# Two gated cross-attention layers with routed GELU and lookup-weight feed-forward blocks

A Trainium2 kernel in raw Bass, and a series of changes to it. Each change is traced through the code, then its result is given.

The kernel handles 16 batch elements as 8 pairs. The generator `steps` yields named steps, and each of the five engines walks the same list and issues only its own part of each step. Pass `i` holds the attention and routed feed-forward of layer 0 for pair `i`, the load of pair `i + 1`, the layer-1 attention of pair `i - 1` and the layer-1 feed-forward of pair `i - 2`; `program` runs these passes as an unrolled prologue, a `Fori` loop and an unrolled epilogue. Buffers such as `x1`, `x2`, `x3`, `prod`, `rs` and `oh` are named without a pair index, so each pair overwrites what the previous pair left. Order comes from semaphores that count finished instructions over all pairs, and most waits compute their count from the pair number, between engines and also between two instructions of one engine.

## The inputs

The reference program's inputs, by name, type and shape:

~~~text
x: float32 [16, 128, 256]
ctx_2048: float32 [16, 128, 256]
mask_Bx1x2048_fk1: float32 [16, 1, 256]
g_xattn: float32 [2]
g_ffn: float32 [2]
L0_xattn_Wq: float32 [128, 128]
L0_xattn_bq: float32 [128]
L0_xattn_Wk: float32 [128, 128]
L0_xattn_bk: float32 [128]
L0_xattn_Wv: float32 [128, 128]
L0_xattn_bv: float32 [128]
L0_ffn_w_r: float32 [256]
L0_ffn_b_r: float32 []
L0_ffn_w1: float32 [256, 1024]
L0_ffn_b1: float32 [1024]
L0_ffn_w2: float32 [1024, 256]
L0_ffn_b2: float32 [256]
L1_xattn_gamma: float32 []
L1_ffn_lut: float32 [16]
L1_ffn_gate_idx: int32 [688, 256]
L1_ffn_up_idx: int32 [688, 256]
L1_ffn_down_idx: int32 [256, 688]
~~~

## The kernel

This version passes the check below. Parts that the changes do not touch are left out, as marked.

~~~python
from contextlib import ExitStack
import numpy as np
import concourse.bass as bass
from concourse import mybir
F32 = mybir.dt.float32
F32R = mybir.dt.float32r
I32 = mybir.dt.int32
U32 = mybir.dt.uint32
ALU = mybir.AluOpType
ACT = mybir.ActivationFunctionType
AX = mybir.AxisListType
B, C, T = 16, 128, 256
NB = 2
NP = B // NB
N = NB * T
DF, FC = 1024, 8
INTER, OC = 688, 6
OM = [min(128, INTER - 128 * o) for o in range(OC)]
KEEP = 64
LUT = 16
EPS = 1e-5
NEG = 1e6
GELU_C = float(np.sqrt(2.0 / np.pi))
class Layer:
    def __init__(self, heads, masked):
        self.H = heads
        self.DH = 128 // heads
        self.HPG = 32 // self.DH
        self.NG = 4
        self.SHIFT = 98 if masked else 96
        self.KE = self.SHIFT + 2 * self.HPG
        self.U = heads * NB
        self.NT = heads // 4
        self.scale = 1.0 / float(np.sqrt(self.DH))
L0 = Layer(16, True)
L1 = Layer(8, False)
NEG0 = NEG / L0.scale
NEG_HI = float(np.round(NEG0 / 2048) * 2048)
NEG_LO = NEG0 - NEG_HI
def lim(count):
    return min(count, NP) if isinstance(count, int) else count
def wait(eng, sem, value):
    if isinstance(value, int) and value <= 0:
        return
    eng.wait_ge(sem, value)
def settle(eng, passed):
    eng.sem_inc(passed, 1)
def flamingo_kernel(nc, a, out):
    with ExitStack() as ctx:
        def sb(name, shape, dt=F32):
            return ctx.enter_context(nc.sbuf_tensor(name, shape, dt))
        def ps(name):
            return ctx.enter_context(nc.psum_tensor(name, [128, 512], F32))
        def sem(name):
            return ctx.enter_context(nc.semaphore(name))
# ... lines 56 to 68 left out
        wu = sb("wu", [128, 2, INTER])
        wd = sb("wd", [128, OC, T])
        lut = sb("lut", [128, LUT], U32)
        lutx = sb("lutx", [128, LUT // 2], U32)
# ... lines 73 to 94 left out
        QT = [sb(f"QT{i}", [128, L.NG, N], F32R) for i, L in enumerate((L0, L1))]
        KM = [sb(f"KM{i}", [128, L.H, N], F32R) for i, L in enumerate((L0, L1))]
        V = [sb(f"V{i}", [128, 2 * NB, L.H, 32]) for i, L in enumerate((L0, L1))]
        mx = sb("mx", [128, NB, 2, L0.H])
        PR = 8
        P = sb("P", [128, PR, 512])
        OG = sb("OG", [128, 2, 512])
# ... lines 102 to 111 left out
        arena = sb("arena", [128, 2816])
        h1 = arena[:, 0:1536].rearrange("p (o n) -> p o n", o=OC)
        xT = arena[:, 1536:2048].rearrange("p (d n) -> p d n", d=2)
        th = arena[:, 2048:2560].rearrange("p (k n) -> p k n", k=2)
        ga1 = arena[:, 2560:2816]
        CH = 384
# ... lines 118 to 137 left out
        oc = [[sem(f"oc{i}{j}") for j in range(2)] for i in range(2)]
        rc, dv, om, xo = ([sem(f"{n}{i}") for i in range(2)] for n in ("rc", "dv", "om", "xo"))
        rt, rtp, rr, set_v = sem("rt"), sem("rtp"), sem("rr"), sem("set_v")
        xsp, xsc, hp, hz = sem("xsp"), sem("xsc"), sem("hp"), sem("hz")
        g_sq, g_in, g_th, g_h = sem("g_sq"), sem("g_in"), sem("g_th"), sem("g_h")
        yp, yc, x2q, x2p, x2c = (sem(n) for n in ("yp", "yc", "x2q", "x2p", "x2c"))
        xtp, xtc, gup, s_th, s_ga, s_h1 = (sem(n) for n in ("xtp", "xtc", "gup", "s_th", "s_ga", "s_h1"))
        passed_sp, passed_dve, passed_pool = sem("passed_sp"), sem("passed_dve"), sem("passed_pool")
        dnp, x4c, stored = sem("dnp"), sem("x4c"), sem("stored")
        NASM = [3 * L0.NG + 3 * L0.H + 3, 3 * L1.NG + 3 * L1.H]
        NCD = [2 * L0.H, 2 * L1.H]
        def f32(ap):
            return ap.bitcast(F32)
        block = ctx.enter_context(nc.Block())
        def unit(k):
            return 4 * (k // 8) + k % 4, k // 4 % 2
        LKC = 19
        LKN = LKC * 12
        def lookup_chunk(c):
            if c < 8:
                w = (wg, wu)[c // 4]
                return w[:, :, :].rearrange("p d n -> p (d n)"), (c % 4) * 344, 344
            return wd[:, :, :].rearrange("p o n -> p (o n)"), (c - 8) * 384, 384
        def steps(i, m0=True, e0=True, f0=True, m1=True, f1=True):
            q, r, nx = i - 1, i - 2, i + 1
            if m0:
                yield "load", nx, 0
            if m1:
                yield "norm1", q, 0
                yield "split1", q, 0
                yield "assemble1", q, 0
            if f1:
                yield "norm3", r, 0
                yield "turn3", r, 0
                yield "up3", r, 0
            if m1:
                yield "values1", q, 0
            if f1:
                yield "up3", r, 1
            lut_at = {} if f1 else {0: {8: 2, 20: 3}, 1: {8: 6, 20: 7}, -1: {0: 0}}.get(i, {})
            lut_at2 = {} if f1 else {0: {10: 4, 24: 5}, 1: {4: 8, 10: 9, 17: 10, 24: 11}, -1: {0: 1}}.get(i, {})
            for n in range(L0.U):
                if n in lut_at:
                    yield "lookup", 0, lut_at[n]
                if m0 and n == 4:
                    yield "norm0", nx, 0
                    yield "project0", nx, 0
                if e0:
                    yield "exp0", i, n
                if e0 and n % 4 == 2 and n >= 6:
                    yield "pv0", i, (n - 6) // 4
                    if n % 8 == 6 and n >= 14:
                        yield "out0", i, (n - 14) // 8
                if f1 and n % 6 == 3 and n < 24:
                    yield "up3", r, 2 + n // 6
                if m1 and 12 <= n < 28:
                    yield "max1", q, n - 12
                if f1 and n == 28:
                    yield "down3", r, 0
                if m1 and n == 28:
                    yield "shift1", q, 0
            if e0:
                yield "pv0", i, L0.U // 4 - 1
                yield "out0", i, L0.NT - 1
            if m0:
                yield "assemble0", nx, 0
                yield "values0", nx, 0
            for n in range(6):
                if m1:
                    yield "exp1", q, n
            for n in range(L0.U):
                if n in lut_at2:
                    yield "lookup", 0, lut_at2[n]
                if n == 1 and e0:
                    yield "resid0", i, 0
                if n == 1 and m0:
                    yield "keep0", nx, 0
                if n == 1 and f0:
                    yield "route", i, 0
                if m0:
                    yield "max0", nx, n
                if m1 and n % 3 == 0 and n < 30:
                    u = 6 + n // 3
                    yield "exp1", q, u
                    if u % 4 == 2:
                        yield "pv1", q, (u - 6) // 4
                        if u == 14:
                            yield "out1", q, 0
                if f0:
                    if n == 5:
                        yield "rank", i, 0
                    if n == 9:
                        yield "pick", i, 0
                    if n in (12, 14):
                        yield "up2", i, (n - 12) // 2
                    if n == 15:
                        yield "gelu", i, 0
                    if n == 24:
                        yield "down2", i, 0
                    if n == 27:
                        yield "spread", i, 0
                if n == 28 and m1:
                    yield "pv1", q, L1.U // 4 - 1
                    yield "out1", q, 1
            if m0:
                yield "shift0", nx, 0
            if m1:
                yield "resid1", q, 0
            if f0:
                yield "add2", i, 0
        def program(eng, step):
            for i in (-1, 0, 1):
                for name, p, k in steps(i, m0=True, e0=i >= 0, f0=i >= 0, m1=i >= 1, f1=False):
                    step(name, p, k)
            with eng.Fori(2, NP - 1) as i:
                for name, p, k in steps(i):
                    step(name, p, k)
            for i in (NP - 1, NP, NP + 1):
                for name, p, k in steps(i, m0=False, e0=i < NP, f0=i < NP, m1=i <= NP, f1=True):
                    step(name, p, k)
        def layer(name):
            i = int(name[-1])
            return i, (L0, L1)[i]
        @block.sync
        def _(sp):
            def rows(ap):
                return ap.rearrange("(a d) -> a d", a=1)
            def sp_wait(sem_, value):
                wait(sp, sem_, value)
                if not isinstance(value, int):
                    settle(sp, passed_sp)
            def inputs0(p):
                sp_wait(xcp, p)
                sp_wait(s_vp, p)
                sp_wait(plv, p)
                sp_wait(pm, 3 * p)
                sp_wait(pl0, 6 * p)
                pair = bass.ds(p * NB, NB)
                sp.dma_start(xin[:, :, :], a["x"][pair].rearrange("b c t -> c b t")).then_inc(ld_in, 16)
                sp.dma_start(ctx0[:, :, :], a["ctx_2048"][pair].rearrange("b c t -> c b t")).then_inc(ld_in, 16)
                sp.dma_start(mrA[:, :, :].rearrange("p b t -> p (b t)"),
                             a["mrow"][bass.ds(p, 1), :].to_broadcast([128, N])).then_inc(ld_in, 16)
                sp.dma_start(mc[:, :], a["mcol"][bass.ds(p, 1)].rearrange("a p k -> (a p) k")).then_inc(ld_in, 16)
            def context1(p):
                sp_wait(pl1, 4 * p)
                sp_wait(v1p, p)
                sp.dma_start(ctx1[:, :, :], a["ctx_2048"][bass.ds(p * NB, NB)].rearrange("b c t -> c b t")).then_inc(ld_c1, 16)
            def target_mask(p):
                sp_wait(om[0], p)
                sp.dma_start(mrB[:, :, :].rearrange("p b t -> p (b t)"),
                             a["mrow"][bass.ds(p, 1), :].to_broadcast([128, N])).then_inc(ld_mb, 16)
            for dst, src in ((ident, a["ident"]), (wq, a["wqT"]), (wk, a["wkT"]), (wv, a["wvT"]), (bqk, a["bqk"])):
                sp.dma_start(dst[:, :], src).then_inc(ld_w, 16)
            sp.dma_start(bv[:, :], rows(a["L0_xattn_bv"]).to_broadcast([128, 128])).then_inc(ld_w, 16)
            sp.dma_start(gts[:, :], a["gts"].to_broadcast([128, 5])).then_inc(ld_w, 16)
            sp.dma_start(tril[:, :], a["tril"]).then_inc(ld_b, 16)
            sp.dma_start(iota[:, :], a["iota"].to_broadcast([128, KEEP])).then_inc(ld_b, 16)
            sp.dma_start(wr[:, :], rows(a["L0_ffn_w_r"]).to_broadcast([128, T])).then_inc(ld_b, 16)
            sp.dma_start(br[:, :], a["br"].to_broadcast([128, 1])).then_inc(ld_b, 16)
            sp.dma_start(lut[:, :], rows(a["L1_ffn_lut"]).to_broadcast([128, LUT]).bitcast(U32)).then_inc(ld_b, 16)
            sp.dma_start(wg[:, :, :].bitcast(I32), a["gate_i"]).then_inc(ld_i, 16)
            sp.dma_start(wu[:, :, :].bitcast(I32), a["up_i"]).then_inc(ld_i, 16)
            sp.dma_start(wd[:, :, :].bitcast(I32), a["down_i"]).then_inc(ld_i, 16)
            sp_wait(set_z, 5)
# ... lines 302 to 309 left out
            def step(name, p, k):
                if name in ("assemble0", "assemble1"):
                    i, L = layer(name)
                    sp_wait((pl0, pl1)[i], (6, 4)[i] * (p + 1))
                    sp_wait(sc[i], L.U * p)
                    for j, src in enumerate((qh, qh, ql)):
                        for G in range(L.NG):
                            sp.dma_start(f32(QT[i][32 * j:32 * j + 32, G, :]),
                                         f32(src[32 * G:32 * G + 32, :])).then_inc(asm[i], 16)
                    for j, src in enumerate((kh, kl, kh)):
                        for h in range(L.H):
                            r = 32 * j + L.DH * (h % L.HPG)
                            sp.dma_start(f32(KM[i][r:r + L.DH, h, :]),
                                         f32(src[L.DH * h:L.DH * h + L.DH, :])).then_inc(asm[i], 16)
                    if i == 0:
                        sp_wait(pm, 3 * (p + 1))
                        sp.dma_start(f32(QT[0][96:98, :, :]),
                                     f32(mt[:, :]).unsqueeze(1).to_broadcast([2, L.NG, N])).then_inc(asm[0], 16)
                        for j, src in enumerate((ngh, ngl)):
                            sp.dma_start(f32(KM[0][96 + j:97 + j, :, :]),
                                         f32(src[:, :]).unsqueeze(1).to_broadcast([1, L.H, N])).then_inc(asm[0], 16)
                elif name in ("shift0", "shift1"):
                    i, L = layer(name)
                    sp_wait(cl[i], p + 1)
                    for j, src in enumerate((chi, clo)):
                        for h in range(L.H):
                            r = L.SHIFT + 2 * (h % L.HPG) + j
                            sp.dma_start(f32(QT[i][r:r + 1, h // L.HPG, :]), f32(src[h:h + 1, :])).then_inc(cd[i], 16)
                elif name in ("out0", "out1"):
                    i, L = layer(name)
                    sp_wait(og[i], L.NT * p + k + 1)
                    if k == 0 and i == 0:
                        sp_wait(xo[1], p - 1)
                        sp_wait(xo[0], p)
                    if k == 0 and i == 1:
                        sp_wait(xo[0], lim(p + 2))
                    for g in range(4):
                        r = L.DH * (4 * k + g)
                        for dst, q in ((Oc, 0), (Dc, L.DH)):
                            sp.dma_start(dst[r:r + L.DH, :],
                                         OG[32 * g + q:32 * g + q + L.DH, k % 2, :]).then_inc(oc[i][k % 2], 16)
                elif name == "load":
                    inputs0(p)
                elif name == "keep0":
                    target_mask(p)
                elif name == "route":
                    context1(p)
                elif name == "down3":
                    sp_wait(x4c, p + 1)
                    sp.dma_start(out[bass.ds(p * NB, NB)].rearrange("b c t -> c b t"), xnf1[:, :, :]).then_inc(stored, 16)
            program(sp, step)
            sp.wait_ge(stored, 16 * NP)
        @block.tensor
        def _(pe):
            def mm(o, l, r, start=True, stop=True):
                return nc.tensor.matmul(o, l, r, start=start, stop=stop, skip_group_check=True)
            def step(name, p, k):
                if name == "project0":
# ... lines 368 to 458 left out
                elif name == "rank":
                    wait(pe, rt, 12 * p + 6)
                    wait(pe, x4c, p - 1)
                    wait(pe, x2c, p)
                    for b in range(NB):
                        last = nc.tensor.transpose(pf[:, 128 * b:128 * b + 128], sbc[:, b, :], ident[:, :])
                    last.then_inc(rtp, 1)
                elif name == "pick":
                    wait(pe, rt, 12 * p + 12)
                    for d in range(2):
                        for b in range(NB):
                            o = 128 * d + KEEP * b
                            mm(pf[:, o:o + KEEP], xnf0[:, b, 128 * d:128 * d + 128], oh[:, b, :])
                    nc.tensor.transpose(pf[:, 256:384], oh[:, :, :].rearrange("p b k -> p (b k)"), ident[:, :]).then_inc(xsp, 1)
                elif name == "up2":
                    if k == 0:
# ... lines 475 to 494 left out
                elif name == "turn3":
                    wait(pe, ln[3], 8 * (p + 1))
                    wait(pe, x2c, lim(p + 2))
                    for d in range(2):
                        for b in range(NB):
# ... lines 500 to 502 left out
                elif name == "up3":
# ... lines 504 to 506 left out
                    else:
                        wait(pe, s_h1, OC * p + k)
                    for w, o in ((wg, 0), (wu, T)):
                        for d in range(2):
# ... lines 511 to 513 left out
                elif name == "down3":
                    wait(pe, s_h1, OC * (p + 1))
                    for b in range(NB):
                        for o in range(OC):
                            last = mm(pf[:, T * b:T * b + T], h1[0:OM[o], o, 128 * b:128 * b + 128],
                                      wd[0:OM[o], o, :], start=o == 0, stop=o == OC - 1)
                    last.then_inc(dnp, 1)
            program(pe, step)
        @block.scalar
        def _(act):
            wait(act, ld_w, 16 * 7)
            nc.scalar.activation(tg[:, :], gts[:, 0:4], ACT.Tanh).then_inc(s_tg, 1)
            def step(name, p, k):
                if name == "project0":
                    for dst, bank, prod_, done, j in ((qf, pa, s_qp, s_qf, 0), (kf, pa, s_kp, s_kf, 1)):
                        wait(act, prod_, p + 1)
                        wait(act, pl0, 6 * p)
                        nc.scalar.activation(dst[:, :], bank[:, :], ACT.Identity, bias=bqk[:, j:j + 1]).then_inc(done, 1)
                elif name == "values1":
                    wait(act, v1p, p + 1)
                    wait(act, pvd[1], L1.U // 4 * p)
                    wait(act, set_z, 5)
                    nc.scalar.copy(V[1][:, :, :, 0:L1.DH],
                                   pa[:, :].rearrange("p (j h d) -> p j h d", j=4, h=L1.H)).then_inc(v1c, 1)
                elif name in ("shift0", "shift1"):
                    i, L = layer(name)
                    wait(act, cp[i], p + 1)
                    if i == 0:
                        wait(act, cd[1], 16 * NCD[1] * (p - 1))
                        wait(act, cd[0], 16 * NCD[0] * p)
                    else:
                        wait(act, cd[0], 16 * NCD[0] * lim(p + 2))
                    nc.scalar.activation(chi[0:L.H, :], pa[0:L.H, :], ACT.Copy, scale=-1.0).then_inc(ch[i], 1)
                elif name in ("exp0", "exp1"):
                    i, L = layer(name)
                    wait(act, sc[i], L.U * p + k + 1)
                    if k % 4 == 0:
                        if k >= PR:
                            wait(act, pvd[i], L.U // 4 * p + (k - PR) // 4 + 1)
                        elif i == 0:
                            wait(act, pvd[1], L1.U // 4 * (p - 1))
                            wait(act, pvd[0], L0.U // 4 * p)
                        else:
                            wait(act, pvd[0], L0.U // 4 * lim(p + 2))
                    nc.scalar.activation(P[:, k % PR, :], exq[(k + 2 * i) % 3][:, :], ACT.Exp,
                                         scale=L.scale).then_inc(ex[i], 1)
                elif name == "pick":
                    wait(act, xsp, p + 1)
                    wait(act, hp, 2 * p)
                    wait(act, x2p, p)
                    nc.scalar.copy(xsT[:, :, :].rearrange("p d k -> p (d k)"), pf[:, 0:256]).then_inc(xsc, 1)
                    nc.scalar.copy(ohT[:, :], pf[:, 256:384]).then_inc(xsc, 1)
                elif name == "gelu":
                    wait(act, hz, 2 * (p + 1))
                    nc.scalar.activation(gz[:, :], z[:, :], ACT.Square).then_inc(g_sq, 1)
                    wait(act, g_in, 2 * (p + 1))
                    nc.scalar.activation(gz[:, :], gz[:, :], ACT.Tanh, scale=GELU_C).then_inc(g_th, 1)
                elif name == "turn3":
                    wait(act, xtp, p + 1)
                    wait(act, gup, OC * p)
                    wait(act, lku, LKN)
                    nc.scalar.copy(xT[:, :, :].rearrange("p d n -> p (d n)"), pf[:, :]).then_inc(xtc, 1)
                elif name == "up3":
                    wait(act, gup, OC * p + k + 1)
                    wait(act, s_ga, OC * p + max(k - 1, 0))
                    nc.scalar.activation(th[0:OM[k], k % 2, :], pf[0:OM[k], 0:T], ACT.Tanh, scale=0.5).then_inc(s_th, 1)
            program(act, step)
        @block.vector
        def _(dve):
            def norm(i, x, xn, p):
                n0 = 8 * p
                wait(dve, ln[i], n0)
                for b in range(NB):
                    nc.vector.bn_stats(stat[i][:, b, :], x[:, b, :]).then_inc(ln[i], 1)
                wait(dve, ln[i], n0 + 2)
                settle(dve, passed_dve)
                for b in range(NB):
                    nc.vector.bn_aggr(mv[i][:, b, :], stat[i][:, b, :]).then_inc(ln[i], 1)
                wait(dve, ln[i], n0 + 4)
                nc.vector.tensor_scalar(rstd[i][:, :], mv[i][:, :, 1], EPS, None, ALU.add).then_inc(ln[i], 1)
                wait(dve, ln[i], n0 + 5)
                wait(dve, ln[i], n0 + 6)
                for b in range(NB):
                    nc.vector.tensor_scalar(xn[:, b, :], x[:, b, :], mv[i][:, b, 0:1], rstd[i][:, b:b + 1],
                                            ALU.subtract, ALU.mult).then_inc(ln[i], 1)
            def lookup(c):
# ... lines 600 to 602 left out
                def do(ins):
                    ins.then_inc(lku, 1)
                    at[0] += 1
                    dve.wait_ge(lku, at[0])
                m0, m1, m2, m3, t1, t2, t3 = (x[:, 0:n] for x in lk)
                do(nc.vector.tensor_scalar(m0.bitcast(I32), idx.bitcast(I32), 31, 31, ALU.logical_shift_left, ALU.arith_shift_right))
                for m, bit in ((m1, 2), (m2, 4), (m3, 8)):
                    do(nc.vector.tensor_scalar(m, idx, bit, None, ALU.bitwise_and))
                def leaf(dst, j):
                    do(nc.vector.tensor_scalar(dst, m0, lutx[:, j:j + 1], lut[:, 2 * j:2 * j + 1],
                                               ALU.bitwise_and, ALU.bitwise_xor))
                def four(dst, tmp, j):
                    leaf(dst, 2 * j)
                    leaf(tmp, 2 * j + 1)
                    do(nc.vector.copy_predicated(dst, m1, tmp))
                four(idx, t1, 0)
                four(t2, t1, 1)
# ... lines 620 to 636 left out
            def step(name, p, k):
# ... lines 638 to 641 left out
                elif name == "norm1":
                    wait(dve, x2c, p + 1)
                    wait(dve, pl1, 4 * p)
                    norm(2, x2, xn1, p)
                elif name == "norm3":
                    wait(dve, xo[1], p + 1)
                    wait(dve, stored, 16 * p)
                    norm(3, x3, xnf1, p)
# ... lines 650 to 652 left out
                    wait(dve, asm[0], 16 * NASM[0] * p)
                    m = mrA[:, :, :].rearrange("p b t -> p (b t)")
                    nc.vector.tensor_scalar(mt[:, :], m[0:2, :], 1.0, None, ALU.mult).then_inc(pm, 1)
                    nc.vector.tensor_scalar(ngh[:, :], m[0:1, :], -1.0, NEG_HI, ALU.add, ALU.mult).then_inc(pm, 1)
                    nc.vector.tensor_scalar(ngl[:, :], m[0:1, :], -1.0, NEG_LO, ALU.add, ALU.mult).then_inc(pm, 1)
                    wait(dve, s_vp, p + 1)
                    wait(dve, plv, p)
                    nc.vector.tensor_tensor(vf[:, :].rearrange("p (j n) -> p j n", j=4),
                                            pa[:, :].rearrange("p (j n) -> p j n", j=4),
                                            bv[:, :].unsqueeze(1).to_broadcast([128, 4, 128]), ALU.add).then_inc(s_vf, 1)
                elif name in ("max0", "max1"):
                    i, L = layer(name)
                    wait(dve, mp[i], L.U * p + k + 1)
                    if k == 0 and i == 0:
                        wait(dve, cp[1], p - 1)
                        wait(dve, cp[0], p)
                    if k == 0 and i == 1:
                        wait(dve, cp[0], lim(p + 2))
                    h, b = k // 2, k % 2
                    nc.vector.tensor_reduce(mx[:, b, :, h], mxp[k % 2][:, :].rearrange("p (s t) -> p s t", s=2),
                                            AX.X, ALU.max).then_inc(md[i], 1)
                elif name in ("shift0", "shift1"):
                    i, L = layer(name)
                    wait(dve, ch[i], p + 1)
                    nc.vector.scalar_tensor_tensor(out=clo[0:L.H, :], in0=pa[0:L.H, :], scalar=-1.0,
                                                   in1=f32(chi[0:L.H, :]), op0=ALU.mult,
                                                   op1=ALU.subtract).then_inc(cl[i], 1)
                elif name in ("out0", "out1"):
                    i, L = layer(name)
                    wait(dve, pvd[i], L.U // 4 * p + 2 * k + 2)
                    if k >= 2:
                        wait(dve, oc[i][k % 2], 128 * (2 * p + 1))
                    elif i == 0:
                        wait(dve, oc[1][k % 2], 128 * (p - 1))
                        wait(dve, oc[0][k % 2], 128 * 2 * p)
                    else:
                        wait(dve, oc[0][k % 2], 128 * 2 * lim(p + 2))
                    nc.vector.tensor_copy(OG[:, k % 2, :], pv[:, :]).then_inc(og[i], 1)
                elif name in ("resid0", "resid1"):
                    i, L = layer(name)
                    for slot in range(2):
                        wait(dve, oc[i][slot], 128 * L.NT // 2 * (p + 1))
                    nc.vector.reciprocal(Dc[:, :], Dc[:, :]).then_inc(rc[i], 1)
                    wait(dve, rc[i], p + 1)
                    nc.vector.tensor_tensor(Oc[:, :], Oc[:, :], Dc[:, :], ALU.mult).then_inc(dv[i], 1)
                    flat = lambda t: t[:, :, :].rearrange("p b t -> p (b t)")
                    if i == 0:
                        wait(dve, om[0], p + 1)
                        wait(dve, xcp, p + 1)
                        wait(dve, x2c, p)
                        wait(dve, s_tg, 4)
                        nc.vector.scalar_tensor_tensor(out=flat(x1), in0=Oc[:, :], scalar=tg[:, 0:1], in1=flat(xr0),
                                                       op0=ALU.mult, op1=ALU.add).then_inc(xo[0], 1)
                    else:
                        wait(dve, dv[1], p + 1)
                        wait(dve, x4c, p)
                        nc.vector.scalar_tensor_tensor(out=flat(x3), in0=Oc[:, :], scalar=tgx[:, 0:1], in1=flat(x2),
                                                       op0=ALU.mult, op1=ALU.add).then_inc(xo[1], 1)
                elif name == "route":
                    wait(dve, xo[0], p + 1)
                    wait(dve, xsp, p)
                    norm(1, x1, xnf0, p)
                    wait(dve, ln[1], 8 * (p + 1))
                    wait(dve, rtp, p)
                    wait(dve, rt, 12 * p)
                    for b in range(NB):
                        wait(dve, rt, 12 * p + b)
                        settle(dve, passed_dve)
                        nc.vector.tensor_tensor_reduce(prod[:, :], xnf0[:, b, :], wr[:, :], 1.0, 0.0, ALU.mult,
                                                       ALU.add, rs[:, b, 0:1]).then_inc(rt, 1)
                    wait(dve, rt, 12 * p + 2)
                    for b in range(NB):
                        nc.vector.tensor_scalar(rs[:, b, 1:2], rs[:, b, 0:1], br[:, 0:1], None, ALU.add).then_inc(rt, 1)
                    wait(dve, rt, 12 * p + 4)
                    for b in range(NB):
                        nc.vector.tensor_scalar(sbc[:, b, :], tril[:, :], 0.0, rs[:, b, 1:2], ALU.mult,
                                                ALU.add).then_inc(rt, 1)
                elif name == "rank":
                    wait(dve, rtp, p + 1)
                    wait(dve, xsp, p)
                    for b in range(NB):
                        row = pf[:, 128 * b:128 * b + 128]
                        nc.vector.tensor_scalar(prod[:, 0:128], row, rs[:, b, 1:2], None, ALU.is_gt).then_inc(rt, 1)
                        nc.vector.scalar_tensor_tensor(out=prod[:, 128:256], in0=row, scalar=rs[:, b, 1:2],
                                                       in1=tril[:, :], op0=ALU.is_equal, op1=ALU.mult).then_inc(rr, 1)
                        wait(dve, rr, 2 * p + b + 1)
                        wait(dve, rt, 12 * p + 7 + 3 * b)
                        settle(dve, passed_dve)
                        nc.vector.tensor_tensor_reduce(prod[:, 0:128], prod[:, 0:128], prod[:, 128:256], 1.0, 0.0,
                                                       ALU.add, ALU.add, rs[:, b, 2:3]).then_inc(rt, 1)
                        wait(dve, rt, 12 * p + 8 + 3 * b)
                        nc.vector.tensor_scalar(oh[:, b, :], iota[:, :], rs[:, b, 2:3], None, ALU.is_equal).then_inc(rt, 1)
                elif name == "up2":
                    wait(dve, hp, 2 * p + k + 1)
                    wait(dve, yp, p)
                    nc.vector.tensor_tensor(z[:, 512 * k:512 * k + 512].rearrange("p (f n) -> p f n", f=4),
                                            pf[:, :].rearrange("p (f n) -> p f n", f=4),
                                            b1[:, 4 * k:4 * k + 4].unsqueeze(2).to_broadcast([128, 4, 128]),
                                            ALU.add).then_inc(hz, 1)
                elif name == "down2":
                    wait(dve, g_th, p + 1)
                    nc.vector.scalar_tensor_tensor(out=z[:, :], in0=gz[:, :], scalar=1.0, in1=z[:, :],
                                                   op0=ALU.add, op1=ALU.mult).then_inc(g_h, 1)
                    wait(dve, yp, p + 1)
                    wait(dve, x2p, p)
                    nc.vector.scalar_tensor_tensor(out=y0[:, :], in0=pf[:, 0:T], scalar=0.5, in1=b2[:, :],
                                                   op0=ALU.mult, op1=ALU.add).then_inc(yc, 1)
                elif name == "add2":
                    wait(dve, x2p, p + 1)
                    wait(dve, xo[1], p)
                    nc.vector.scalar_tensor_tensor(out=x2[:, :, :], in0=pf[:, :].rearrange("p (b t) -> p b t", b=NB),
                                                   scalar=tg[:, 1:2], in1=x1[:, :, :],
                                                   op0=ALU.mult, op1=ALU.add).then_inc(x2c, 1)
                elif name == "up3":
                    m = OM[k]
                    wait(dve, s_th, OC * p + k + 1)
                    wait(dve, s_h1, OC * p + k)
                    nc.vector.scalar_tensor_tensor(out=ga1[0:m, :], in0=th[0:m, k % 2, :], scalar=1.0,
                                                   in1=pf[0:m, 0:T], op0=ALU.add, op1=ALU.mult).then_inc(s_ga, 1)
                    wait(dve, s_ga, OC * p + k + 1)
                    wait(dve, dnp, p)
                    nc.vector.tensor_tensor(h1[0:m, k, :], ga1[0:m, :], pf[0:m, T:2 * T], ALU.mult).then_inc(s_h1, 1)
                elif name == "down3":
                    wait(dve, dnp, p + 1)
                    nc.vector.scalar_tensor_tensor(out=xnf1[:, :, :], in0=pf[:, :].rearrange("p (b t) -> p b t", b=NB),
                                                   scalar=tgx[:, 1:2], in1=x3[:, :, :],
                                                   op0=ALU.mult, op1=ALU.add).then_inc(x4c, 1)
            program(dve, step)
        @block.gpsimd
        def _(pool):
            for i, L in enumerate((L0, L1)):
                nc.gpsimd.memset(V[i][:, :, :, L.DH:32], 0.0).then_inc(set_v, 1)
            nc.gpsimd.memset(mhalf[:, :], -0.5).then_inc(set_v, 1)
            wait(pool, set_v, 3)
            for i, L in enumerate((L0, L1)):
                nc.gpsimd.memset(V[i][:, :, :, L.DH:2 * L.DH], 1.0).then_inc(set_z, 1)
            def split(src, hi, lo, sm, n):
                settle(pool, passed_pool)
                nc.gpsimd.tensor_scalar(hi, src, 1.0, None, ALU.mult).then_inc(sm, 1)
                wait(pool, sm, n)
                nc.gpsimd.tensor_tensor(lo, src, f32(hi), ALU.subtract).then_inc(sm, 1)
            def step(name, p, k):
                flat = lambda t: t[:, :, :].rearrange("p b t -> p (b t)")
                if name in ("norm0", "route", "norm1", "norm3"):
                    i = ("norm0", "route", "norm1", "norm3").index(name)
                    wait(pool, ln[i], 8 * p + 5)
                    nc.gpsimd.tensor_tensor(rstd[i][:, :], rstd[i][:, :], mhalf[:, :], ALU.pow).then_inc(ln[i], 1)
                elif name == "project0":
                    wait(pool, ld_in, 64 * (p + 1))
                    wait(pool, asm[0], 16 * NASM[0] * p)
                    wait(pool, asm[1], 16 * NASM[1] * (p - 1))
                    m = flat(mrA)
                    for j, (t, done, hi, lo) in enumerate(((qf, s_qf, qh, ql), (kf, s_kf, kh, kl))):
                        wait(pool, done, p + 1)
                        nc.gpsimd.tensor_tensor(t[:, :], t[:, :], m, ALU.mult).then_inc(pl0, 1)
                        wait(pool, pl0, 6 * p + 3 * j + 1)
                        split(t[:, :], hi[:, :], lo[:, :], pl0, 6 * p + 3 * j + 2)
                elif name == "values0":
                    wait(pool, s_vf, p + 1)
                    wait(pool, pvd[0], L0.U // 4 * p)
                    nc.gpsimd.tensor_tensor(V[0][:, :, :, 0:L0.DH], vf[:, :].rearrange("p (j h d) -> p j h d", j=4, h=L0.H),
                                            mc[:, :].unsqueeze(2).unsqueeze(3).to_broadcast([128, 4, L0.H, L0.DH]),
                                            ALU.mult).then_inc(plv, 1)
                elif name == "split1":
                    wait(pool, ln[2], 8 * (p + 1))
                    wait(pool, ld_c1, 16 * (p + 1))
                    wait(pool, asm[0], 16 * NASM[0] * lim(p + 2))
                    split(flat(xn1), qh[:, :], ql[:, :], pl1, 4 * p + 1)
                    split(flat(ctx1), kh[:, :], kl[:, :], pl1, 4 * p + 3)
                elif name == "keep0":
                    wait(pool, ln[0], 8 * (p + 1))
                    wait(pool, xo[0], p)
                    settle(pool, passed_pool)
                    nc.gpsimd.tensor_scalar(flat(xr0), flat(xin), 1.0, None, ALU.mult).then_inc(xcp, 1)
                elif name == "resid0":
                    wait(pool, dv[0], p + 1)
                    wait(pool, ld_mb, 16 * (p + 1))
                    nc.gpsimd.tensor_tensor(Oc[:, :], Oc[:, :], flat(mrB), ALU.mult).then_inc(om[0], 1)
                elif name == "gelu":
                    wait(pool, g_sq, p + 1)
                    settle(pool, passed_pool)
                    nc.gpsimd.tensor_scalar(gz[:, :], gz[:, :], 0.044715, 1.0, ALU.mult, ALU.add).then_inc(g_in, 1)
                    wait(pool, g_in, 2 * p + 1)
                    nc.gpsimd.tensor_tensor(gz[:, :], gz[:, :], z[:, :], ALU.mult).then_inc(g_in, 1)
            program(pool, step)
def kernel(**inputs):
    import numpy as _np
    import concourse.bacc as _bacc
    from concourse import mybir as _mybir
    from concourse.bass_utils import run_bass_kernel_spmd as _run
    v = {k: _np.asarray(x) for k, x in inputs.items()}
    chunks = lambda w, n: _np.pad(w, ((0, n * 128 - w.shape[0]), (0, 0))).reshape(n, 128, -1).transpose(1, 0, 2)
    laid = {
# ... lines 846 to 848 left out
        "gts": _np.stack([v["g_xattn"][0], v["g_ffn"][0], v["g_xattn"][1], v["g_ffn"][1],
                          v["L1_xattn_gamma"]]).reshape(1, 5),
        "mrow": v["mask_Bx1x2048_fk1"].reshape(NP, N),
        "mcol": v["mask_Bx1x2048_fk1"].reshape(NP, NB * 2, 128).transpose(0, 2, 1),
        "L0_ffn_w_r": v["L0_ffn_w_r"], "br": v["L0_ffn_b_r"].reshape(1, 1),
        "L0_ffn_w1": v["L0_ffn_w1"], "b1c": v["L0_ffn_b1"].reshape(FC, 128).T,
        "L0_ffn_w2": v["L0_ffn_w2"], "L0_ffn_b2": v["L0_ffn_b2"],
        "L1_ffn_lut": v["L1_ffn_lut"],
        "gate_i": chunks(v["L1_ffn_gate_idx"].T, 2), "up_i": chunks(v["L1_ffn_up_idx"].T, 2),
        "down_i": chunks(v["L1_ffn_down_idx"].T, OC),
        "ident": _np.eye(128, dtype=_np.float32), "tril": _np.tril(_np.ones((128, 128), _np.float32), -1),
        "iota": _np.arange(KEEP, dtype=_np.float32).reshape(1, KEEP),
    }
    nc = _bacc.Bacc("TRN2", target_bir_lowering=False, num_devices=1)
    arrays, aps = {}, {}
    for name, x in laid.items():
        x = _np.ascontiguousarray(x)
        arrays[f"in_{name}"] = x
        aps[name] = nc.dram_tensor(f"in_{name}", x.shape, _mybir.dt.from_np(x.dtype), kind="ExternalInput").ap()
    out = nc.dram_tensor("out", (B, C, T), _mybir.dt.from_np(_np.dtype("float32")), kind="ExternalOutput").ap()
# ... lines 869 to 872 left out
~~~

## The check

Each version is built for the chip and then run in the instruction-level simulator with its race detector on. The run must end, and the outputs must be finite and agree with the reference within bounds. A version can fail by a data race (a PSUM bank conflict among them), a semaphore race, a deadlock, NaN or inf, wrong values, a read of memory that it has not written, or a refusal by the build. The simulator fills memory that was never written with NaN and refuses most reads of bytes that still belong to an earlier tile.

## Change 1, to the kernel above

~~~diff
--- before.py
+++ after.py
@@ -759,14 +759,12 @@
                                                    op0=ALU.mult, op1=ALU.add).then_inc(yc, 1)
                 elif name == "add2":
                     wait(dve, x2p, p + 1)
-                    wait(dve, xo[1], p)
                     nc.vector.scalar_tensor_tensor(out=x2[:, :, :], in0=pf[:, :].rearrange("p (b t) -> p b t", b=NB),
                                                    scalar=tg[:, 1:2], in1=x1[:, :, :],
                                                    op0=ALU.mult, op1=ALU.add).then_inc(x2c, 1)
                 elif name == "up3":
                     m = OM[k]
                     wait(dve, s_th, OC * p + k + 1)
-                    wait(dve, s_h1, OC * p + k)
                     nc.vector.scalar_tensor_tensor(out=ga1[0:m, :], in0=th[0:m, k % 2, :], scalar=1.0,
                                                    in1=pf[0:m, 0:T], op0=ALU.add, op1=ALU.mult).then_inc(s_ga, 1)
                     wait(dve, s_ga, OC * p + k + 1)
~~~

The change removes the wait on `xo[1]` before `add2` writes `x2`, and the wait on `s_h1` before `up3` writes `ga1`. Two things are to be checked: whether `add2` overwrites `x2` only after `resid1` of the previous pair has read it, and whether `up3` overwrites `ga1` only after the product into `h1` for the preceding chunk has read it.

In the pass `i = 1`, `steps` ends with `"resid1", q, 0` for pair 0 and then `"add2", i, 0` for pair 1, both on the vector engine. `resid1` reads `in1=flat(x2)` and raises `xo[1]` to 1; `add2` writes all of `x2`. Between them stands only `wait(dve, x2p, p + 1)`, a count of 2, which reports `spread`, yielded at `n == 27`. `resid1` waits for `oc[1]`, whose `out1` copies need the `pv1` yielded at `n == 28`. The tensor engine is therefore past `spread` before that read begins, and `x2p` says nothing about it. Issue order is no completion either: the Trainium skill's "VectorE: DVE Perf Modes" calls the gap between two ops no data-visibility fence. The write of `x2` races with the read.

`up3` first appears in the pass `i = 2`, so it is not met earlier. Between the chunks of a pair its `ga1` stays ordered through `wait(pe, s_h1, OC * p + k)`, then `gup`, then `s_th`: 3, 4 and 4 for chunk 3 of pair 0.

Verdict: it fails with a data race.

Result: the version failed with a data race.

~~~text
RaceCondition: Single-core race (core 0)
WRITE(x2) without proper synchronization with prior op READ(x2) which is DVE instruction #468, but this WRITE is only synchronized with DVE instructions through #467.
Prior Instruction I-5154 : DVE TensorScalarPtr wait:S[dv1]>=1 out=[dt.float32@x3_set:[[512, 128], [1, 512]]] in=[dt.float32@Oc_set:[[512, 128], [1, 512]], dt.float32@tgx_set:[[2, 128], [1, 1]], dt.float32@x2_set:[[512, 128], [1, 512]]] op0=AluOpType.mult reverse0=False op1=AluOpType.add reverse1=False apply_transpose=False is_tensor_scalar_addr=False is_scalar_tensor_tensor=True is_tensor_tensor_scan=False negate_second_output=False  update:S[xo1]++1
[cut]
~~~

## Change 2, to the kernel above

~~~diff
--- before.py
+++ after.py
@@ -246,10 +246,10 @@
             if f0:
                 yield "add2", i, 0
         def program(eng, step):
-            for i in (-1, 0, 1):
-                for name, p, k in steps(i, m0=True, e0=i >= 0, f0=i >= 0, m1=i >= 1, f1=False):
+            for i in (-1, 0, 1, 2):
+                for name, p, k in steps(i, m0=True, e0=i >= 0, f0=i >= 0, m1=i >= 1, f1=i >= 2):
                     step(name, p, k)
-            with eng.Fori(2, NP - 1) as i:
+            with eng.Fori(3, NP - 1) as i:
                 for name, p, k in steps(i):
                     step(name, p, k)
             for i in (NP - 1, NP, NP + 1):
@@ -699,13 +699,11 @@
                     if i == 0:
                         wait(dve, om[0], p + 1)
                         wait(dve, xcp, p + 1)
-                        wait(dve, x2c, p)
                         wait(dve, s_tg, 4)
                         nc.vector.scalar_tensor_tensor(out=flat(x1), in0=Oc[:, :], scalar=tg[:, 0:1], in1=flat(xr0),
                                                        op0=ALU.mult, op1=ALU.add).then_inc(xo[0], 1)
                     else:
                         wait(dve, dv[1], p + 1)
-                        wait(dve, x4c, p)
                         nc.vector.scalar_tensor_tensor(out=flat(x3), in0=Oc[:, :], scalar=tgx[:, 0:1], in1=flat(x2),
                                                        op0=ALU.mult, op1=ALU.add).then_inc(xo[1], 1)
                 elif name == "route":
~~~

The change moves the pass `i = 2` out of the `Fori` loop into the unrolled prologue, and removes the waits on `x2c` in `resid0` and `x4c` in `resid1`. Two things are to be checked: whether `program` still runs every step of every pair exactly once, and whether `x1` and `x3` are overwritten only after `add2` and `down3` of the previous pair have read them.

`NP` is 8. The prologue takes `i` from -1 to 2, `eng.Fori(3, NP - 1)` takes 3 to 6, and the last list takes 7, 8 and 9. At `i = 2` all five flags are true, like the defaults of `steps(i)`. The `m0` steps use `i + 1` for `i` from -1 to 6, `e0` and `f0` use `i` from 0 to 7, `m1` uses `i - 1` from 1 to 8, and `f1` uses `i - 2` from 2 to 9. Each covers pairs 0 to 7 once.

`add2` of pair `p - 1` reads `x1` and brings `x2c` to `p`. In pass `i = p`, `norm1` handles pair `p - 1`, so the vector engine waits for `x2c` at `p` there, ahead of `resid0`.

`down3` of pair `p - 1` reads `x3` and brings `x4c` to `p`. The sync engine waits for that count in its own `down3`, then issues the `out1` copies of pair `p`. `resid1` needs `oc[1]` at `128 * (p + 1)` in each slot, and the last 128 come from those copies, so its write follows the read.

Verdict: it passes the check.

Result: the version passed the check.

## Change 3, to the kernel above

~~~diff
--- before.py
+++ after.py
@@ -699,13 +699,11 @@
                     if i == 0:
                         wait(dve, om[0], p + 1)
                         wait(dve, xcp, p + 1)
-                        wait(dve, x2c, p)
                         wait(dve, s_tg, 4)
                         nc.vector.scalar_tensor_tensor(out=flat(x1), in0=Oc[:, :], scalar=tg[:, 0:1], in1=flat(xr0),
                                                        op0=ALU.mult, op1=ALU.add).then_inc(xo[0], 1)
                     else:
                         wait(dve, dv[1], p + 1)
-                        wait(dve, x4c, p)
                         nc.vector.scalar_tensor_tensor(out=flat(x3), in0=Oc[:, :], scalar=tgx[:, 0:1], in1=flat(x2),
                                                        op0=ALU.mult, op1=ALU.add).then_inc(xo[1], 1)
                 elif name == "route":
~~~

The change removes the wait on `x2c` before `resid0` writes `x1` and the wait on `x4c` before `resid1` writes `x3`. Two things are to be checked: whether `resid0` overwrites `x1` only after `add2` of the previous pair has read it, and whether `resid1` overwrites `x3`, in the loop and the epilogue, only after `down3` of the previous pair has read it.

`add2` of pair `p - 1` reads `in1=x1[:, :, :]` and raises `x2c` to `p`. `resid0` of pair `p` runs in pass `i = p`. Early in that pass `steps` yields `"norm1", q, 0` with `q = p - 1`, and its vector part starts with `wait(dve, x2c, p + 1)`, here the count `p`. `m1` is true for every `i` from 1 to 8, so this wait stands before `resid0` of pairs 1 to 7. The write of `x1` follows the read.

`down3` of pair `p - 1` reads `x3` and raises `x4c` to `p`. In the same pass, `i = p + 1`, the sync engine reaches `down3` at `n == 28` of the first loop over `n` and waits for `x4c` at `p`. Only afterwards does it issue the `out1` copies of pair `p`, 128 counts per slot of `oc[1]`. `resid1` waits for `128 * (p + 1)` in both slots, so it needs those copies. In the epilogue pass `i = 8`, pair 7 has `x4c` at 7 and `oc[1]` at 1024, so the order holds there too.

Verdict: it passes the check.

Result: the version passed the check.

## Change 4, on top of change 2

~~~diff
--- before.py
+++ after.py
@@ -699,11 +699,13 @@
                     if i == 0:
                         wait(dve, om[0], p + 1)
                         wait(dve, xcp, p + 1)
+                        wait(dve, x2c, p)
                         wait(dve, s_tg, 4)
                         nc.vector.scalar_tensor_tensor(out=flat(x1), in0=Oc[:, :], scalar=tg[:, 0:1], in1=flat(xr0),
                                                        op0=ALU.mult, op1=ALU.add).then_inc(xo[0], 1)
                     else:
                         wait(dve, dv[1], p + 1)
+                        wait(dve, x4c, p)
                         nc.vector.scalar_tensor_tensor(out=flat(x3), in0=Oc[:, :], scalar=tgx[:, 0:1], in1=flat(x2),
                                                        op0=ALU.mult, op1=ALU.add).then_inc(xo[1], 1)
                 elif name == "route":
@@ -712,7 +714,6 @@
                     norm(1, x1, xnf0, p)
                     wait(dve, ln[1], 8 * (p + 1))
                     wait(dve, rtp, p)
-                    wait(dve, rt, 12 * p)
                     for b in range(NB):
                         wait(dve, rt, 12 * p + b)
                         settle(dve, passed_dve)
~~~

The change puts back the waits on `x2c` in `resid0` and `x4c` in `resid1`, and removes the wait on `rt` at `12 * p` ahead of the loop in `route`. Two things are to be checked: whether `route` writes `prod` and `rs` only after `rank` of the previous pair has finished with them, and whether the restored waits name counts already due when reached.

Each pair raises `rt` 12 times. `route` gives six: two from `tensor_tensor_reduce`, two for `rs[:, b, 1:2]`, two for `sbc`. `rank` gives three for each `b`, the last being the write of `oh`, which reads `rs[:, b, 2:3]`. The write of `prod[:, 128:256]` counts in `rr`, and `rank` itself waits for it before its reduction. A count of `12 * p` thus means that every use of `prod` and `rs` by pair `p - 1` has ended. Inside the loop in `route`, `wait(dve, rt, 12 * p + b)` at `b = 0` asks for exactly `12 * p`, and it stands before the first `tensor_tensor_reduce`.

`resid0` of pair `p` asks for `x2c` at `p`. `add2` of pairs 0 to `p - 1` supplies these counts in passes up to `i = p - 1`, all earlier. `resid1` of pair `p`, in pass `i = p + 1`, asks for `x4c` at `p`. `down3` of pair `p - 1` is yielded in that same pass at `n == 28`, ahead of `resid1`, and completes the count. Neither wait can block.

Verdict: it passes the check.

Result: the version passed the check.

## Change 5, on top of change 4

~~~diff
--- before.py
+++ after.py
@@ -714,6 +714,7 @@
                     norm(1, x1, xnf0, p)
                     wait(dve, ln[1], 8 * (p + 1))
                     wait(dve, rtp, p)
+                    wait(dve, rt, 12 * p)
                     for b in range(NB):
                         wait(dve, rt, 12 * p + b)
                         settle(dve, passed_dve)
@@ -758,7 +759,6 @@
                                                    op0=ALU.mult, op1=ALU.add).then_inc(yc, 1)
                 elif name == "add2":
                     wait(dve, x2p, p + 1)
-                    wait(dve, xo[1], p)
                     nc.vector.scalar_tensor_tensor(out=x2[:, :, :], in0=pf[:, :].rearrange("p (b t) -> p b t", b=NB),
                                                    scalar=tg[:, 1:2], in1=x1[:, :, :],
                                                    op0=ALU.mult, op1=ALU.add).then_inc(x2c, 1)
~~~

The change puts the wait on `rt` at `12 * p` back into `route` and removes the wait on `xo[1]` before `add2` writes `x2`. Two things are to be checked: whether the increments of `rt` from earlier pairs reach `12 * p` before `route` waits for it, and whether `add2` overwrites `x2` only after `resid1` of the previous pair has read it.

A pair adds 12 to `rt`: six in `route` and, with three for each `b`, six in `rank`. `rank` of pair `p - 1` is issued one pass before `route` of pair `p`, on the same vector queue, so all `12 * p` increments are due before the wait. The loop's own wait at `b = 0` names the same count. This place holds.

`resid1` of pair 0 and `add2` of pair 1 are neighbours at the end of the pass `i = 1`. The first reads `flat(x2)` and signals `xo[1]`; the second overwrites `x2` after nothing but `wait(dve, x2p, p + 1)`. That count, 2, belongs to `spread` at `n == 27`. The `oc[1]` counts that `resid1` needs depend on `out1`, and so on the `pv1` at `n == 28`, which the tensor engine issues after `spread`. `x2p` can thus be full before `resid1` starts. The Trainium skill's "VectorE: DVE Perf Modes" gives the gap between two vector ops as start-to-start, not as a fence for data. No semaphore puts the read of `x2` before the write, which is a data race.

Verdict: it fails with a data race.

Result: the version failed with a data race.

~~~text
RaceCondition: Single-core race (core 0)
WRITE(x2) without proper synchronization with prior op READ(x2) which is DVE instruction #468, but this WRITE is only synchronized with DVE instructions through #467.
Prior Instruction I-6069 : DVE TensorScalarPtr wait:S[dv1]>=1 out=[dt.float32@x3_set:[[512, 128], [1, 512]]] in=[dt.float32@Oc_set:[[512, 128], [1, 512]], dt.float32@tgx_set:[[2, 128], [1, 1]], dt.float32@x2_set:[[512, 128], [1, 512]]] op0=AluOpType.mult reverse0=False op1=AluOpType.add reverse1=False apply_transpose=False is_tensor_scalar_addr=False is_scalar_tensor_tensor=True is_tensor_tensor_scan=False negate_second_output=False  update:S[xo1]++1
[cut]
~~~

## Change 6, on top of change 4

~~~diff
--- before.py
+++ after.py
@@ -714,6 +714,7 @@
                     norm(1, x1, xnf0, p)
                     wait(dve, ln[1], 8 * (p + 1))
                     wait(dve, rtp, p)
+                    wait(dve, rt, 12 * p)
                     for b in range(NB):
                         wait(dve, rt, 12 * p + b)
                         settle(dve, passed_dve)
@@ -728,7 +729,6 @@
                                                 ALU.add).then_inc(rt, 1)
                 elif name == "rank":
                     wait(dve, rtp, p + 1)
-                    wait(dve, xsp, p)
                     for b in range(NB):
                         row = pf[:, 128 * b:128 * b + 128]
                         nc.vector.tensor_scalar(prod[:, 0:128], row, rs[:, b, 1:2], None, ALU.is_gt).then_inc(rt, 1)
~~~

The change puts the wait on `rt` at `12 * p` back into `route` and removes the wait on `xsp` at the start of `rank` on the vector engine. Two things are to be checked: whether `rank` overwrites `oh` only after the matmuls and transpose in `pick` of the previous pair have read it, and whether `rt` reaches `12 * p` before `route` waits for it.

In `pick` the tensor engine reads `oh` in four matmuls and then in a transpose, and the transpose carries `.then_inc(xsp, 1)`. After `pick` of pair `p - 1` the count is `p`. The Trainium skill's "TensorE: Matmul & The Clock Gate" states that matmuls complete in program order and that a transpose is a matmul, so this count covers all five reads. On the vector engine `route` of pair `p` executes `wait(dve, xsp, p)` before its `norm`. `steps` yields `route` at `n == 1` and `rank` at `n == 5` of the same pass, so the vector queue has passed that wait before `rank` writes `oh`. For pair 0 there is no earlier reader.

`route` raises `rt` six times and `rank` three times for each of two values of `b`, 12 per pair. Both run on the vector queue, and `rank` of pair `p - 1` belongs to the pass before `route` of pair `p`. The `12 * p` increments are all issued ahead of the wait, 12 for pair 1 and 84 for pair 7, so it is met.

Verdict: it passes the check.

Result: the version passed the check.
